# A change to a kernel

A Trainium2 kernel in raw Bass. Each change is traced through the code before it is run; then its result is given, and at the end why.

## The reference

~~~python
import numpy as np
import jax
import jax.numpy as jnp
def _softmax(x, axis=-1):
    return jax.nn.softmax(x, axis=axis)
def _gelu(x):
    return jax.nn.gelu(x, approximate=True)
def _silu(x):
    return jax.nn.silu(x)
def _sigmoid(x):
    return jax.nn.sigmoid(x)
def _layernorm(x, axis=-1, eps=1e-05):
    m = jnp.mean(x, axis=axis, keepdims=True)
    v = jnp.var(x, axis=axis, keepdims=True)
    return (x - m) / jnp.sqrt(v + eps)
def _scatter_add(tgt, idx, src, axis=0):
    return tgt.at[idx].add(src)
def _segment_sum(src, seg, n):
    return jax.ops.segment_sum(src, seg, n)
kernel_name = 'mk_prb_d1_jaxref_r2_d10c29'
def setup_inputs(seed: int=0):
    np.random.seed(seed)
    _w = jnp.asarray
    def _L0_attn_setup():
        import jax, jax.numpy as jnp
        import numpy as np
        B, S, D, H = (4, 1024, 512, 16)
        HD = D // H
        key = jax.random.key(seed)
        ks = jax.random.split(key, 5)
        s = 1.0 / np.sqrt(D)
        return {'x': jax.random.normal(ks[0], (B, S, D), dtype=jnp.float32), 'W_attn': jax.random.normal(ks[1], (D, 3 * D), dtype=jnp.float32) * s, 'b_attn': jnp.zeros((3 * D,), dtype=jnp.float32), 'W_proj': jax.random.normal(ks[2], (D, D), dtype=jnp.float32) * s, 'b_proj': jnp.zeros((D,), dtype=jnp.float32)}
    _L0_attn_in = _L0_attn_setup()
    def _L0_ffn_setup():
        import jax, jax.numpy as jnp
        import numpy as np
        BLOCK = 16
        _GRID = jnp.array([0.0, 0.5, 1.0, 1.5, 2.0, 3.0, 4.0, 6.0], dtype=jnp.float32)
        _MID = jnp.array([0.25, 0.75, 1.25, 1.75, 2.5, 3.5, 5.0], dtype=jnp.float32)
        def fp4_quant_dequant(x):
            shape = x.shape
            xb = x.reshape(shape[:-1] + (shape[-1] // BLOCK, BLOCK))
            scale = jnp.max(jnp.abs(xb), axis=-1, keepdims=True) / 6.0
            scale = jnp.maximum(scale, jnp.float32(1e-12))
            xn = xb / scale
            idx = jnp.searchsorted(_MID, jnp.abs(xn))
            q = _GRID[idx] * jnp.sign(xn) * scale
            return q.reshape(shape)
        def fp4_linear(x, w):
            xq = fp4_quant_dequant(x)
            wq = fp4_quant_dequant(w)
            return jnp.einsum('bsk,nk->bsn', xq, wq)
        key = jax.random.key(seed)
        k1, k2, k3, k4 = jax.random.split(key, 4)
        H, I = (512, 1408)
        x = jax.random.normal(k1, (4, 2048, H), dtype=jnp.float32)
        w_gate = jax.random.normal(k2, (I, H), dtype=jnp.float32) * 0.02
        w_up = jax.random.normal(k3, (I, H), dtype=jnp.float32) * 0.02
        w_down = jax.random.normal(k4, (H, I), dtype=jnp.float32) * 0.02
        return {'x': x, 'w_gate': w_gate, 'w_up': w_up, 'w_down': w_down}
    _L0_ffn_in = _L0_ffn_setup()
    _d = {'L0_attn_x': _L0_attn_in['x'], 'L0_attn_W_attn': _L0_attn_in['W_attn'], 'L0_attn_b_attn': _L0_attn_in['b_attn'], 'L0_attn_W_proj': _L0_attn_in['W_proj'], 'L0_attn_b_proj': _L0_attn_in['b_proj'], 'L0_ffn_w_gate': _L0_ffn_in['w_gate'], 'L0_ffn_w_up': _L0_ffn_in['w_up'], 'L0_ffn_w_down': _L0_ffn_in['w_down']}
    _x0 = _d['L0_attn_x']
    _d['L0_attn_x'] = jax.random.normal(jax.random.fold_in(jax.random.key(seed), 1), (8, 1024, 512), dtype=_x0.dtype)
    del _x0
    return _d
def reference(L0_attn_x, L0_attn_W_attn, L0_attn_b_attn, L0_attn_W_proj, L0_attn_b_proj, L0_ffn_w_gate, L0_ffn_w_up, L0_ffn_w_down):
    def _L0_attn_ref(x, W_attn, b_attn, W_proj, b_proj):
        import jax, jax.numpy as jnp
        import numpy as np
        B, S, D, H = (4, 1024, 512, 16)
        HD = D // H
        Bx, Sx, Dx = x.shape
        qkv = x @ W_attn + b_attn
        q, k, v = jnp.split(qkv, 3, axis=-1)
        q = q.reshape(Bx, Sx, H, HD).transpose(0, 2, 1, 3)
        k = k.reshape(Bx, Sx, H, HD).transpose(0, 2, 1, 3)
        v = v.reshape(Bx, Sx, H, HD).transpose(0, 2, 1, 3)
        att = jnp.einsum('bhqd,bhkd->bhqk', q, k) * HD ** (-0.5)
        causal = jnp.tril(jnp.ones((Sx, Sx), dtype=bool))
        att = jnp.where(causal[None, None], att, -jnp.inf)
        att = jax.nn.softmax(att, axis=-1)
        y = jnp.einsum('bhqk,bhkd->bhqd', att, v)
        y = y.transpose(0, 2, 1, 3).reshape(Bx, Sx, Dx)
        return y @ W_proj + b_proj
    def _L0_ffn_ref(x, w_gate, w_up, w_down):
        import jax, jax.numpy as jnp
        import numpy as np
        BLOCK = 16
        _GRID = jnp.array([0.0, 0.5, 1.0, 1.5, 2.0, 3.0, 4.0, 6.0], dtype=jnp.float32)
        _MID = jnp.array([0.25, 0.75, 1.25, 1.75, 2.5, 3.5, 5.0], dtype=jnp.float32)
        def fp4_quant_dequant(x):
            shape = x.shape
            xb = x.reshape(shape[:-1] + (shape[-1] // BLOCK, BLOCK))
            scale = jnp.max(jnp.abs(xb), axis=-1, keepdims=True) / 6.0
            scale = jnp.maximum(scale, jnp.float32(1e-12))
            xn = xb / scale
            idx = jnp.searchsorted(_MID, jnp.abs(xn))
            q = _GRID[idx] * jnp.sign(xn) * scale
            return q.reshape(shape)
        def fp4_linear(x, w):
            xq = fp4_quant_dequant(x)
            wq = fp4_quant_dequant(w)
            return jnp.einsum('bsk,nk->bsn', xq, wq)
        gate = fp4_linear(x, w_gate)
        y = fp4_linear(x, w_up)
        h = jax.nn.silu(gate) * y
        return fp4_linear(h, w_down)
    x = L0_attn_x
    xn = _layernorm(x, axis=-1)
    x = x + _L0_attn_ref(xn, L0_attn_W_attn, L0_attn_b_attn, L0_attn_W_proj, L0_attn_b_proj) + _L0_ffn_ref(xn, L0_ffn_w_gate, L0_ffn_w_up, L0_ffn_w_down)
    return x
_drawn_inputs = setup_inputs
def setup_inputs(seed=0):
    import zlib
    import numpy as np
    out = dict(_drawn_inputs(seed))
    spreads = {'L0_attn_b_attn': (0.0, 0.1), 'L0_attn_b_proj': (0.0, 0.1)}
    factors = {}
    for name, (base, spread) in spreads.items():
        noise = np.random.default_rng([zlib.crc32(name.encode()), seed]).standard_normal(out[name].shape)
        drawn = base * np.exp(spread * noise) if base else spread * noise
        out[name] = jnp.asarray(drawn.astype(out[name].dtype))
    for name, factor in factors.items():
        out[name] = (out[name] * factor).astype(out[name].dtype)
    return out
~~~

## The kernel

This version passes the check below. Parts that the changes do not touch are left out, as marked.

~~~python
from contextlib import ExitStack
import concourse.bass as bass
from concourse import mybir
P = 128
ALU = mybir.AluOpType
ACT = mybir.ActivationFunctionType
AX = mybir.AxisListType
F32 = mybir.dt.float32
F32R = mybir.dt.float32r
BF16 = mybir.dt.bfloat16
HEADS = 16
EPS = 1e-5
# ... lines 13 to 17 left out
class Memory:
    def __init__(self, nc):
        self.nc, self.top, self.start = nc, -(-nc.sbuf_base // 32) * 32, {}
    def after(self, name, shape, dt=F32):
        self.start[name] = self.top
        size = 4 if dt in (F32, F32R) else 2
        for n in shape[1:]:
            size *= n
        self.top += -(-size // 32) * 32
        return self.nc.alloc_sbuf_tensor_at(name, shape, dt, offset=self.start[name])
    def over(self, name, shape, dt, below, skip=0):
        return self.nc.alloc_sbuf_tensor_at(name, shape, dt, offset=self.start[below] + skip)
# ... lines 30 to 36 stand in the diff
    ST = S // P
    HG = P // HD
    G = HEADS // HG
    PAIRS = HEADS // 2
    HP = 2 * HD
    QC = 512
    NQ = S // QC
    PER = QC // P
    NQK = 2 * G * NQ
# ... lines 46 to 50 left out
    NPARTS = sum(len(parts) for parts in PARTS)
    PART0 = [sum(len(parts) for parts in PARTS[:kt]) for kt in range(ST + 1)]
# ... lines 53 to 55 left out
    for kt in range(RINGED - 1):
        PT0[kt] = 2 * P * sum(ST - k for k in range(kt))
    PT0[RINGED - 1] = PT0[1]
    PT_COLS = 2 * P * sum(ST - k for k in range(RINGED - 1))
    TAIL0 = {kt: 2 * P * sum(ST - k for k in range(RINGED, kt)) for kt in range(RINGED, ST)}
    TAIL = 2 * P * sum(ST - k for k in range(RINGED, ST))
# ... lines 62 to 65 left out
    SUMS = sum(summed(p) for p in range(PAIRS))
    TILES = 2 * ST
    TILE = [(h, q) for h in range(2) for t in range(ST // 2) for q in (ST // 2 + t, ST // 2 - 1 - t)]
    SHARE = [2, 3, 3, 2, 2, 2, 2, 0]
    M_UNIT = 2
    EARLY = TILES - sum(SHARE[:M_UNIT + 1])
    DEN_UNIT = 1
    Y_UNIT = ST - 1
    def beside(p, u):
        first = TILES + EARLY + p * TILES + sum(SHARE[:u])
        return [divmod(n, TILES) for n in range(first, first + SHARE[u]) if n < PAIRS * TILES]
    AHEAD = 2 * NQ
    QK = [(g, r, c) for c in range(NQ) for g in range(AHEAD // 2) for r in range(2)]
# ... lines 79 to 85 stand in the diff
    DN = {use: i for i, use in enumerate(DENSE)}
    ND = len(DENSE)
    assert NQ == 2 and XR == PER and AHEAD == ST - XR and len(QK) == NQK and len(PROJ) == NQK + ST + ST - XR
    assert ND % 2 == 0 and (PAIRS * NPARTS) % ST_RING == 0
    F = w_gate.shape[0]
# ... lines 91 to 97 stand in the diff
        return ctx.enter_context(nc.semaphore(name))
    norm_stats = sb("norm_stats", [P, B * ST, 2])
    wa = sb("wa", [P, 2, KC, 3 * D], F32R)
    stack01 = sb("stack01", [P, 2, 4, S], F32R)
    arena = sb("arena", [P, 2, KC, S], F32R)
    stage = sb("stage", [P, 2, 2, QC])
    v = sb("v", [P, ST, D])
# ... lines 105 to 107 left out
    xs = sb("xs", [P, XR, D])
    yt = sb("yt", [P, G, S])
    wp = sb("wp", [P, KC, D])
    bqk = sb("bqk", [P, 2 * G])
    bvc = sb("bvc", [P, KC])
    bp = sb("bp", [P, D])
# ... lines 114 to 117 left out
    rob = sb("rob", [P, 4, D])
# ... lines 119 to 124 left out
    shared.xsc = sb("xsc", [P, 3, D // BLK])
# ... lines 126 to 163 left out
    den_copy = sem("a_den_copy")
    inv_in = sem("a_inv_in")
    last_inverted = sem("a_last_inverted")
    y_div = sem("a_y_div")
    res_in = [sem(f"a_res_in{i}") for i in range(2)]
# ... lines 169 to 175 stand in the diff
    q_full, q_hi, q_lo = sem("a_q_full"), sem("a_q_hi"), sem("a_q_lo")
    q_out = [sem(f"a_q_out{i}") for i in range(2)]
    wgu_in = sem("a_wgu_in")
    wd_in = sem("a_wd_in")
    ONE = 1
    LOOPED = [*x_in, bn_part, bn_tile, var_eps, rstd, normed, kept, d_full, t_full, t_hi, t_lo, qk_hi, qk_lo, *qk_out,
              v_done, *stack_in, s_full, s_max, m_full, m_hi, m_lo, m_in, st_full, st_exp, pv_done, summed_up, den_full,
              den_copy, den_in, inverted, last_inverted, inv_out, inv_in, y_div, *res_in, o_res, o_sum, *o_out,
# ... lines 184 to 190 stand in the diff
        s = p % SLOTS
        return stack01[:, s] if s < 2 else arena[:, s - 2]
    def bank(kind, i):
        return ps_dense[:, DN[kind, i] % 2]
# ... lines 195 to 197 left out
    def v_head(t, p, h):
        first = (2 * p + h) * HD
        return v[:, t, first:first + HD]
# ... lines 201 to 212 left out
    def y_rows(h, s):
        first = (h + 2 * s) * HD
        return slice(first, first + HD)
# ... lines 216 to 222 left out
        return ps_dense[:, 1] if p % 2 == 0 else ps_y[:, :]
    def den_bank(p):
        return ps_dense[:, 0] if p < PAIRS - 1 else ps_s[:, 0:QC]
    NDEN = PAIRS - 1
# ... lines 227 to 239 stand in the diff
        eng.wait_ge(d_full, ONE + b * ND + DN[kind, i] + 1)
    def x_bank(t):
        return ps_st[:, t % ST_RING]
    HALVES = [(use, half) for use in PROJ for half in (0, 1)][-3 - TILES:-3]
    FIRST = {half: n for n, half in enumerate(HALVES)}
    NEEDS = {("QK", i): (c + 1) * PER for i, (_, _, c) in enumerate(QK)}
    NEEDS.update({("V", t): t + 1 for t in range(ST)})
    def batches(eng, body):
# ... lines 248 to 253 stand in the diff
                sp.wait_ge(w_lo, k - 1)
            sp.dma_start(w_stage(k), w_attn[k * P:(k + 1) * P, :]).then_inc(w_load[k % 2], DMA)
        rows = w_proj.rearrange("(k p) n -> p k n", p=P)
        sp.dma_start(wp[:, :, :], rows).then_inc(b_load, DMA)
        sp.dma_start(bqk[:, :], b_attn[0:2 * D].rearrange("(g p) -> p g", p=P),
                     allow_slow_non_contiguous=True).then_inc(b_load, DMA)
        sp.dma_start(bvc[:, :], b_attn[2 * D:3 * D].rearrange("(g p) -> p g", p=P),
                     allow_slow_non_contiguous=True).then_inc(b_load, DMA)
        sp.dma_start(bp[:, :], b_proj.unsqueeze(0).to_broadcast([P, D])).then_inc(b_load, DMA)
# ... lines 263 to 265 left out
        sp.dma_start(ones_scratch.rearrange("o (t n) -> (o t) n", n=HD), ones[0:2 * S // HD, :]).then_inc(ones_out, DMA)
        sp.wait_ge(ones_out, DMA)
        def load_x(b, t):
            sp.wait_ge(t_hi, ONE + b * ST + max(t - XR + 1, 0))
# ... lines 270 to 286 stand in the diff
            def stack_loads(p):
                g, o = p * 2 // HG, p * 2 % HG * HD
                loads = [(stack(p)[j * HD:(j + 1) * HD, 2 * r:2 * r + 2],
                          qk_scratch[r, part, g, o:o + HP].rearrange("(h d) n -> d h n", h=2))
                         for r, parts in ((0, (0, 1, 0)), (1, (0, 0, 1))) for j, part in enumerate(parts)]
                loads.append((stack(p)[KS:KM, 2:4], ones_scratch.unsqueeze(1).to_broadcast([2, 2, S])))
# ... lines 293 to 300 left out
            loaded = sp.snap(ONE + b * (PAIRS // SLOTS) * LOADS * DMA)
            for s in range(SLOTS):
                sp.wait_ge(stack_in[s], loaded)
            waiting = stack_loads(0) + stack_loads(1)
            for i, (g, r, c) in enumerate(QK):
# ... lines 306 to 312 stand in the diff
                for _ in range(LOADS_AFTER.get(i, 0)):
                    load(*waiting.pop(0))
                if i == 6:
                    store_unit(0)
                    if final:
# ... lines 318 to 324 stand in the diff
            later = stack_loads(2) + stack_loads(3)
            sp.wait_ge(v_done, ONE + b * ST + ST)
            load(*later.pop(LOADS - 1))
            sent = sp.snap(ONE + b * (NQK // 2) * DMA + (NQK // 2) * DMA)
# ... lines 329 to 332 left out
            def den_rows(p):
                sp.wait_ge(den_copy, ONE + b * NDEN + p + 1)
                for r in range(2 * 2):
                    rows = QC // den.shape[1]
                    sp.dma_start(den[r * rows:(r + 1) * rows, :],
                                 dn[r * HD:r * HD + 1].rearrange("o (a k) -> o a k", k=den.shape[1])).then_inc(den_in, DMA)
            def spread(p):
                sp.wait_ge(inverted, ONE + b * NDEN + p + 1)
                sp.dma_start(inv_scratch.rearrange("h (a k) -> (h a) k", k=den.shape[1]), inv[:, :]).then_inc(inv_out, DMA)
                sp.wait_ge(inv_out, ONE + b * NDEN * DMA + (p + 1) * DMA)
                for r in range(2 * 2):
                    sp.dma_start(ob[r * HD:(r + 1) * HD, 0],
                                 inv_scratch[r // 2, r % 2 * QC:(r % 2 + 1) * QC].unsqueeze(0).to_broadcast([HD, QC]))\
                      .then_inc(inv_in, DMA)
            for p in range(PAIRS):
# ... lines 348 to 353 left out
                if p == PAIRS - 3:
                    if final:
                        shared.load_first(sp)
# ... lines 357 to 359 left out
                if p + SLOTS < PAIRS:
                    sp.wait_ge(st_exp, ONE + b * PAIRS * NPARTS + (p + 1) * NPARTS)
                    for args in stack_loads(p + SLOTS):
                        load(*args)
# ... lines 364 to 370 stand in the diff
        pool.memset(causal[:, :], 0.0)
        pool.memset(mx[:, :], 0.0).then_inc(zeroed, 1)
        pool.memset(eps[:, :], EPS)
        pool.memset(mhalf[:, :], -0.5)
# ... lines 375 to 390 left out
        def body(b, final):
            for t in range(XR, ST):
                inv_std(b, t)
            def x_and_bias(t):
                pool.wait_ge(res_in[t % 2], ONE + b * (ST // 2) * DMA + (t // 2 + 1) * DMA)
                nc.gpsimd.tensor_tensor(res[:, t % 2], res[:, t % 2], bp[:, :], ALU.add).then_inc(o_res, 1)
            def sum_up(p, kt):
                pool.wait_ge(st_exp, ONE + b * PAIRS * NPARTS + p * NPARTS + PART0[kt + 1])
                if kt > 1:
                    pool.wait_ge(summed_up, ONE + b * SUMS + p * RINGED + kt)
                both = stage[:, :, :, :].rearrange("p h a n -> p h (a n)")
                cols = slice(kt * P, S)
                if kt == 0:
                    nc.gpsimd.tensor_tensor(both[:, :, 0:P], exps(0)[:, :, 0:P], ones[:, 0:1].unsqueeze(2).to_broadcast([P, 2, P]),
                                            ALU.mult).then_inc(summed_up, 1)
                elif kt == 1:
                    nc.gpsimd.tensor_tensor(both[:, :, cols], exps(0)[:, :, cols], exps(1), ALU.add).then_inc(summed_up, 1)
                else:
                    nc.gpsimd.tensor_tensor(both[:, :, cols], both[:, :, cols], exps(kt), ALU.add).then_inc(summed_up, 1)
            for i in range(2):
                pool.wait_ge(qk_out[i], ONE + b * (NQK // 2) * DMA + (NQK // 2) * DMA)
            for p in range(PAIRS):
                if p == PAIRS - 1 and not final:
                    inv_std(b + 1, 0, XR)
                if p:
                    pool.wait_ge(den_full, ONE + b * PAIRS + p)
                for kt in SUM_ORDER[:summed(p)]:
                    sum_up(p, kt)
            pool.wait_ge(bias_sum, 1)
            for t in range(ST):
                x_and_bias(t)
        batches(pool, body)
    def vector(dve):
        for k in range(KC):
# ... lines 425 to 428 left out
        for k in range(KC):
# ... lines 430 to 442 left out
        def low_of_x(b, t):
            dve.wait_ge(t_hi, ONE + b * ST + t + 1)
            cols = slice(t * P, (t + 1) * P)
            nc.vector.tensor_tensor(arena[:, 1, :, cols], x_bank(t).rearrange("p (k n) -> p k n", k=KC),
# ... lines 447 to 455 left out
        def body(b, final):
# ... lines 457 to 482 left out
            def divide(p):
# ... lines 484 to 488 left out
                first = p % 2 * HP
                for s in range(2):
                    rows = slice(s * HP, (s + 1) * HP)
                    nc.vector.tensor_tensor(by_tile(yt[first:first + HP, p // 2])[:, s::2], by_tile(y_bank(p)[rows]),
# ... lines 493 to 500 left out
                nc.vector.tensor_tensor(ob[:, k % 2], bank("P", k), res[:, k % 2], ALU.add).then_inc(o_sum, 1)
            def low_of_qk(i):
                g, r, c = QK[i]
                dve.wait_ge(qk_hi, ONE + b * NQK + i + 1)
                nc.vector.scalar_tensor_tensor(out=stage[:, i % 2, 1].bitcast(F32R), in0=bank("QK", i),
# ... lines 506 to 508 left out
            def v_of(t):
                filled(dve, b, "V", t)
                nc.vector.tensor_copy(v[:, t], bank("V", t)).then_inc(v_done, 1)
            def link(n, step, ins):
                ins.then_inc(q_chain, 1)
                dve.wait_ge(q_chain, ONE + n * LINKS + step)
            def wide(a):
                return a.unsqueeze(2).to_broadcast([P, NB, BLK])
# ... lines 517 to 523 stand in the diff
                link(n, 2, nc.vector.tensor_scalar(sc[:, 1], sc[:, 0], 1.0 / 6.0, MIN_SCALE, ALU.mult, ALU.max))
                link(n, 3, nc.vector.reciprocal(sc[:, 2], sc[:, 1]))
# ... lines 526 to 532 stand in the diff
                nc.vector.scalar_tensor_tensor(out=d, in0=a, scalar=1.5 * ROUND, in1=d, op0=ALU.max,
                                               op1=ALU.subtract).then_inc(q_d, 1)
# ... lines 535 to 541 stand in the diff
                                        ALU.subtract).then_inc(q_lo, 1)
            def keep():
                dve.wait_ge(rstd, ONE + b * ST + ST)
                nc.vector.tensor_copy(norm_stats[:, bass.ds(b * ST, ST), :], mv[:, :, :]).then_inc(kept, 1)
            aside = {("QK", 0): [(stats, b, 4)], ("QK", 1): [(norm, b, 4), (stats, b, 5)],
                     ("QK", 2): [(norm, b, 5), (stats, b, 6)], ("QK", 3): [(norm, b, 6), (stats, b, 7)],
                     ("V", 0): [(norm, b, 7), (keep,)]}
            for use in PROJ:
                kind, i = use
                if (use, 0) in FIRST:
                    row_max(0, FIRST[use, 0])
                if (use, 1) in FIRST:
                    row_max(0, FIRST[use, 1])
                {"T": lambda t: low_of_x(b, t), "QK": low_of_qk, "V": v_of}[kind](i)
                for step, *args in aside.get(use, []):
                    step(*args)
                if use == ("V", 2):
                    scale_unit(0)
                if use == ("QK", 4):
                    round_unit(0)
                if use == ("QK", 5):
# ... lines 563 to 578 stand in the diff
            for n in range(EARLY):
                row_max(1, n)
            for p in range(PAIRS):
                for u in range(ST):
                    tiles = beside(p, u)
# ... lines 584 to 595 left out
                    if p == PAIRS - 1 and u == M_UNIT:
                        if final:
                            shared.quantise_first(dve)
# ... lines 599 to 609 left out
            else:
                shared.low_of_first(dve)
# ... lines 612 to 626 left out
        batches(dve, body)
    def scalar(act):
        for k in range(KC):
            act.wait_ge(w_load[k % 2], (k // 2 + 1) * DMA)
            nc.scalar.activation(wa[:, 0, k], w_stage(k), ACT.Copy).then_inc(w_hi, 1)
        act.wait_ge(w_lo, KC)
        act.wait_ge(b_load, 4 * DMA)
        def high_of_x(b, t):
            act.wait_ge(t_full, ONE + b * ST + t + 1)
            nc.scalar.activation(arena[:, 0, :, t * P:(t + 1) * P],
# ... lines 637 to 673 stand in the diff
                if kind != "QK":
                    continue
                g, r, _ = QK[i]
                act.wait_ge(qk_out[i % 2], ONE + b * (NQK // 2) * DMA + (i // 2) * DMA)
                filled(act, b, "QK", i)
                nc.scalar.activation(stage[:, i % 2, 0].bitcast(F32R), bank("QK", i), ACT.Identity,
                                     bias=bqk[:, r * G + g:r * G + g + 1]).then_inc(qk_hi, 1)
            def load(k):
                t = OUT[k]
                act.wait_ge(o_sum, ONE + b * ST + max(k - 1, 0))
                act.dma_start(res[:, k % 2], x[b, t * P:(t + 1) * P, :]).then_inc(res_in[k % 2], DMA)
            for i in range(2):
                act.wait_ge(q_out[i], ONE + (slot_turns(b, 2 + i) + (i == 0 and final)) * 2 * DMA)
# ... lines 687 to 698 stand in the diff
                    if kt == RINGED - 1:
                        act.wait_ge(pv_done, ONE + b * PAIRS * ST + p * ST + 2)
                        act.wait_ge(summed_up, ONE + b * SUMS + p * RINGED + FREED[1])
                    elif kt < RINGED and p:
# ... lines 703 to 716 left out
            act.wait_ge(den_full, ONE + b * PAIRS + PAIRS)
            for k in range(2):
                load(k)
            if not final:
# ... lines 721 to 730 stand in the diff
                act.wait_ge(o_sum, ONE + b * ST + k + 1)
                act.dma_start(acc[b, t * P:(t + 1) * P, :], ob[:, k % 2]).then_inc(o_out[k % 2], DMA)
                if k + 2 < ST:
                    load(k + 2)
                if k == 0:
                    magnitudes(one)
                if k == 2:
                    magnitudes(two)
                if k == 3:
                    high_of_unit(one)
                if k == 5:
                    high_of_unit(two)
# ... lines 743 to 749 stand in the diff
        pe.wait_ge(consts, 2)
        for k in range(KC):
            pe.wait_ge(bias_cols, k + 1)
            last = nc.tensor.matmul(ps_y[:, :], yt[:, k, 0:P], wp[:, k, :], start=k == 0, stop=k == KC - 1)
        last.then_inc(bias_full, 1)
        def transpose_x(b, t):
            pe.wait_ge(t_lo, ONE + b * ST + max(t - ST_RING + 1, 0))
            pe.wait_ge(normed, ONE + b * ST + t + 1)
            for k in range(KC):
# ... lines 759 to 763 left out
        def body(b, final):
            def emptied(kind, i):
                n = DN[kind, i] - 2
# ... lines 767 to 770 left out
                s, per = {"QK": (qk_lo, NQK), "V": (v_done, ST), "P": (o_sum, ST)}[k]
                pe.wait_ge(s, ONE + b * per + j + 1)
            def split_product(use, left, right):
                terms = [(k, lh, rh) for k in range(KC) for lh, rh in ((0, 0), (0, 1), (1, 0))]
                for n, (k, lh, rh) in enumerate(terms):
                    if n == len(terms) // 2 and (use, 0) in FIRST:
                        scores(0, FIRST[use, 0])
                        mask_scores(0, FIRST[use, 0])
                    last = nc.tensor.matmul(bank(*use), left(lh, k), right(rh, k), start=n == 0, stop=n == len(terms) - 1)
                last.then_inc(d_full, 1)
                if (use, 1) in FIRST:
                    scores(0, FIRST[use, 1])
                    mask_scores(0, FIRST[use, 1])
            def scores(p, n):
# ... lines 785 to 787 left out
                if n == 0:
                    pe.wait_ge(stack_in[p % SLOTS], ONE + b * (PAIRS // SLOTS) * LOADS * DMA
                               + (p // SLOTS + 1) * LOADS * DMA)
                if (n == 0 and p == 1) or (n == 1 and p > 1):
                    pe.wait_ge(m_lo, ONE + b * PAIRS + p)
                if p > 1 and n == EARLY + sum(SHARE[:DEN_UNIT]) + 1:
# ... lines 794 to 802 left out
                h, q = TILE[n]
                nc.tensor.matmul(scores_bank(p, n)[:, q * P:(q + 1) * P], identb[:, :], causal[:, :], start=False,
                                 stop=True).then_inc(s_full, 1)
            def maxima(p):
# ... lines 807 to 813 stand in the diff
                    last = nc.tensor.transpose(ps_y[:, k * P:(k + 1) * P], unit_space[i % 2][:, 1, k * P:(k + 1) * P],
                                               ident[:, :])
                last.then_inc(q_full, 1)
            def transposed_scores(p, kt, i):
# ... lines 818 to 840 left out
            def denominators(p):
                pe.wait_ge(summed_up, ONE + b * SUMS + p * RINGED + summed(p))
                if p + 2 < PAIRS:
                    pe.wait_ge(s_max, ONE + b * PAIRS * TILES + (p + 2) * TILES + EARLY + sum(SHARE[:DEN_UNIT]))
# ... lines 845 to 857 left out
            for use in PROJ:
                kind, i = use
                if kind == "T":
                    transpose_x(b, i)
                    continue
                emptied(*use)
                if NEEDS[use] > split:
                    split = NEEDS[use]
                    pe.wait_ge(t_lo, ONE + b * ST + split)
                if kind == "QK":
                    g, r, c = QK[i]
                    split_product(use, lambda l, k: wa[:, l, k, r * D + g * P:r * D + (g + 1) * P],
                                  lambda l, k: arena[:, l, k, c * QC:(c + 1) * QC])
                else:
                    split_product(use, lambda l, k: arena[:, l, k, i * P:(i + 1) * P],
# ... lines 873 to 881 stand in the diff
            pe.wait_ge(v_done, ONE + b * ST + ST)
            for n in range(EARLY):
                scores(1, n)
                mask_scores(1, n)
# ... lines 886 to 926 left out
            else:
                shared.transpose_first(pe)
# ... lines 929 to 931 left out
                    last = nc.tensor.matmul(bank("P", k), yt[:, g, t * P:(t + 1) * P], wp[:, g, :],
                                            start=g == 0, stop=g == G - 1)
# ... lines 934 to 954 left out
        batches(pe, body)
    def all_quantised(eng):
        for i in range(2):
            eng.wait_ge(q_out[i], ONE + (UNITS + 1 - i) // 2 * 2 * DMA)
    def all_added(eng):
        for i in range(2):
            eng.wait_ge(o_out[i], ONE + B * (ST // 2) * DMA)
    def projected(eng):
        eng.wait_ge(o_sum, ONE + B * ST)
    def x_read(eng):
        eng.wait_ge(t_lo, ONE + B * ST)
    shared.norm_stats, shared.ident = norm_stats, ident
    shared.wgu_in, shared.wd_in = wgu_in, wd_in
    shared.all_quantised, shared.all_added, shared.projected, shared.x_read = all_quantised, all_added, projected, x_read
    return sync, gpsimd, vector, scalar, tensor
def feed_forward(nc, ctx, memory, shared, x, F, acc, wq, out):
    N, D = x.shape
    KC, FC = D // P, F // P
    NT = N // P
    CH = [(f, min(512, F - f)) for f in range(0, F, 512)]
    TR = [(f, min(8, FC - f)) for f in range(0, FC, 8)]
    assert len(CH) == 3 and len(TR) == 2
    X_AT = FC * 3 * 2 // 3
    DMA = 16
    def sem(name):
        return ctx.enter_context(nc.semaphore(name))
    over = memory.over
    wgu = over("wgu", [P, 2, 2 * FC, D], F32R, "wa")
    wd = over("wd", [P, 2, FC, D], F32R, "arena", 2 * 2 * FC * D * 4 - 2 * KC * 3 * D * 4 - 2 * 4 * 2 * D * 4)
    xqt = over("xqt", [P, 2, KC, P], F32R, "v", 3 * D * 2 * 4)
    xt = over("xt", [P, D], F32, "xs")
    xq = over("xq", [P, D], F32, "xs", D * 4)
    xa = over("xa", [P, D], F32, "xs", 2 * D * 4)
    xd = over("xd", [P, D], F32, "xs", 3 * D * 4)
# ... lines 989 to 993 left out
    hqt = over("hqt", [P, 2, FC, P], F32R, "yt")
    at = over("at", [P, D], F32, "yt", 2 * FC * P * 4)
    ot = over("ot", [P, D], F32, "yt", 2 * FC * P * 4 + D * 4)
    silu = over("silu", [P, 3, 512], F32, "wp")
    ident, norm_stats, xsc = shared.ident, shared.norm_stats, shared.xsc
    shared.wd = wd
    ps = ctx.enter_context(nc.psum_tensor("f_ps", [P, 3, 2, 512], F32))
    ps_o = ctx.enter_context(nc.psum_tensor("f_ps_o", [P, D], F32))
# ... lines 1002 to 1015 left out
    def wide(a):
        return a.unsqueeze(2).to_broadcast([P, a.shape[1], BLK])
    LINKS = 5
    def quantise(chain, base, src, t, d, a, sc, scaled, absed, abs_value, done, free=lambda: None,
# ... lines 1020 to 1031 left out
        aside()
        nc.vector.wait_ge(absed, abs_value)
        link(nc.vector.scalar_tensor_tensor(out=d, in0=a, scalar=1.5 * ROUND, in1=t, op0=ALU.max, op1=ALU.add))
        nc.vector.scalar_tensor_tensor(out=d, in0=a, scalar=1.5 * ROUND, in1=d, op0=ALU.max,
                                       op1=ALU.subtract).then_inc(done[0], 1)
# ... lines 1037 to 1050 stand in the diff
            sp.dma_start(xt[:, :], x[bass.ds(t * P, P), :]).then_inc(x_in, DMA)
        def load_acc(t):
            sp.dma_start(at[:, :], acc[bass.ds(t * P, P), :]).then_inc(a_in, DMA)
        def store(t):
            sp.wait_ge(o_add, t + 1)
# ... lines 1056 to 1062 stand in the diff
        load_acc(0)
        for t in range(2, 4):
            sp.wait_ge(x_t, t)
            load_x(t)
        with sp.Fori(4, NT) as t:
# ... lines 1068 to 1076 left out
    def load_first(sp):
        shared.x_read(sp)
        sp.dma_start(xt[:, :], x[0:P, :]).then_inc(x_in, DMA)
    shared.load_first = load_first
    def quantise_x(dve, t):
# ... lines 1082 to 1084 left out
        nc.vector.tensor_scalar(xd[:, :], xt[:, :], norm_stats[:, bass.ds(t, 1), 0], norm_stats[:, bass.ds(t, 1), 1],
# ... lines 1086 to 1089 left out
    def low_of_x(dve, t):
        dve.wait_ge(xt_hi, t + 1)
        nc.vector.tensor_tensor(xqt[:, 1], ps[:, 2, 0].rearrange("p (k n) -> p k n", k=KC),
                                xqt[:, 0].bitcast(F32), ALU.subtract).then_inc(xt_lo, 1)
    def vector(dve):
# ... lines 1095 to 1115 left out
        def step(t, first=False, second=False, last=False):
            if not first:
# ... lines 1118 to 1120 left out
            if not first and not second:
                add(t - 2)
            if not first:
# ... lines 1124 to 1130 left out
        shared.all_quantised(dve)
        step(0, first=True)
        step(1, second=True)
        with dve.Fori(2, NT - 1) as t:
# ... lines 1135 to 1141 left out
    shared.quantise_first = lambda dve: quantise_x(dve, 0)
    shared.low_of_first = lambda dve: low_of_x(dve, 0)
# ... lines 1144 to 1146 left out
    def high_of_x(act, t):
        act.wait_ge(xt_full, t + 1)
        nc.scalar.activation(xqt[:, 0], ps[:, 2, 0].rearrange("p (k n) -> p k n", k=KC), ACT.Copy).then_inc(xt_hi, 1)
    shared.abs_first = lambda act: abs_x(act, 0)
    shared.high_of_first = lambda act: high_of_x(act, 0)
    def scalar(act):
# ... lines 1153 to 1164 left out
        def step(t, first=False, last=False):
            if not first:
# ... lines 1167 to 1169 left out
            if not first:
# ... lines 1171 to 1177 left out
        step(0, first=True)
        with act.Fori(1, NT - 1) as t:
# ... lines 1180 to 1184 left out
    def transpose_x(pe, t):
        pe.wait_ge(x_q, t + 1)
        for k in range(KC):
            last = nc.tensor.transpose(ps[:, 2, 0, k * P:(k + 1) * P], xq[:, k * P:(k + 1) * P], ident[:, :])
        last.then_inc(xt_full, 1)
    shared.transpose_first = lambda pe: transpose_x(pe, 0)
    def tensor(pe):
# ... lines 1192 to 1197 left out
        def gate_up(t, c):
            f, n = CH[c]
            for gu in range(2):
                terms = [(k, a, b) for k in range(KC) for a, b in ((0, 0), (0, 1), (1, 0))]
                for i, (k, a, b) in enumerate(terms):
                    last = nc.tensor.matmul(ps[:, [0, 1, 1][c], gu, 0:n].rearrange("p (j n) -> p j n", n=P), xqt[:, a, k],
                                            wgu[:, b, gu * FC + f // P:gu * FC + (f + n) // P, k * P:(k + 1) * P],
                                            start=i == 0, stop=i == len(terms) - 1)
            last.then_inc(gu_full, 1)
        def down(t, next_x=False):
            terms = [(k, a, b) for k in range(FC) for a, b in ((0, 0), (0, 1), (1, 0))]
            for i, (k, a, b) in enumerate(terms):
                if next_x and i == X_AT:
                    transpose_x(pe, t + 2)
                last = nc.tensor.matmul(ps_o[:, :], hqt[:, a, k], wd[:, b, k], start=i == 0, stop=i == len(terms) - 1)
            last.then_inc(o_full, 1)
        def step(t, first=False, second=False, last=False):
            pe.wait_ge(xt_lo, t + 1)
# ... lines 1216 to 1222 stand in the diff
            gate_up(t, 1)
            if not first:
                pe.wait_ge(h_q, t)
                transpose_h(t - 1, 0)
# ... lines 1227 to 1230 left out
            if first:
                transpose_x(pe, t + 1)
            else:
                pe.wait_ge(ht_lo, t * 2)
                if second:
                    pe.wait_ge(shared.wd_in, DOWN_LOADS * DMA)
                    shared.projected(pe)
# ... lines 1238 to 1240 left out
        step(0, first=True)
        step(1, second=True)
        with pe.Fori(2, NT - 1) as t:
# ... lines 1244 to 1253 left out
def layer(nc, x, w_attn, b_attn, w_proj, b_proj, w_gate, w_up, w_down, out):
    B, S, D = x.shape
    groups = D // P
    with ExitStack() as ctx:
        qk_scratch = nc.dram_tensor("qk_scratch", (2, 2, groups, P, S), F32).ap()
# ... lines 1259 to 1271 stand in the diff
        def _(sp):
            attend[0](sp)
            feed[0](sp)
        @block.gpsimd
        def _(pool):
            attend[1](pool)
        @block.vector
        def _(dve):
# ... lines 1280 to 1282 left out
        def _(act):
# ... lines 1284 to 1286 left out
        def _(pe):
# ... lines 1288 to 1291 left out
def kernel(**inputs):
# ... lines 1293 to 1298 left out
    for name in _INS:
        a = _np.ascontiguousarray(inputs[name])
        arrays[f"in_{name}"] = a
        args.append(nc.dram_tensor(f"in_{name}", a.shape, _mybir.dt.from_np(a.dtype), kind="ExternalInput").ap())
    shape = tuple(inputs["L0_attn_x"].shape)
    args.append(nc.dram_tensor("out_0", shape, _mybir.dt.float32, kind="ExternalOutput").ap())
# ... lines 1305 to 1307 left out
~~~

## The check

Each version is built for the chip and then run in the instruction-level simulator with its race detector on. The run must end, and the outputs must be finite and agree with the reference within bounds. A version can fail by a data race, a semaphore race, a deadlock, NaN or inf, wrong values, a read of memory that it has not written, or a refusal by the build. The simulator fills memory that was never written with NaN and refuses most reads of bytes that still belong to an earlier tile.

## Change 1, to the kernel above

~~~diff
--- before.py
+++ after.py
@@ -30,7 +30,7 @@
 class Shared:
     pass
 def attention(nc, ctx, banks, memory, shared, x, w_attn, b_attn, w_proj, b_proj, w_gate, w_up, w_down, qk_scratch, ones_scratch,
-              inv_scratch, acc, raw, wq):
+              inv_scratch, acc, wq):
     B, S, D = x.shape
     HD = D // HEADS
     KC = D // P
@@ -79,7 +79,7 @@
     QK += [(g, r, c) for g in range(AHEAD // 2, G) for r in range(2) for c in range(NQ)]
     GROUP0 = max(i for i, (g, _, _) in enumerate(QK) if g == 0) + 1
     OUT = [*range(ST // 2, ST), *range(ST // 2)]
-    PROJ = """QK0 QK1 QK2 T4 QK3 T5 V0 T6 V1 T7 V2 QK4 QK5 V3 QK6 V4 QK7 V5
+    PROJ = """QK0 QK1 QK2 T4 QK3 T5 V0 T6 V1 T7 V2 QK4 QK5 V3 V4 V5 QK6 QK7
               QK8 QK9 QK10 QK11 QK12 QK13 QK14 QK15 V6 V7""".split()
     PROJ = [(use.rstrip("0123456789"), int(use.lstrip("TQKV"))) for use in PROJ]
     DENSE = [use for use in PROJ if use[0] != "T"] + [("P", k) for k in range(ST)]
@@ -91,7 +91,10 @@
     FC = F // P
     UNITS = 3 * FC
     PER_BATCH = 4
-    assert UNITS == B * PER_BATCH + 1 and D == KC * P and PER_BATCH == 4
+    GATE, UP, DOWN = range(3)
+    LEFT = [(UP, FC - 1), *((DOWN, u) for u in range(B - 1, FC))]
+    REST = [(0, FC - B + 1, GATE, B - 1), (FC - B + 1, B - 1, UP, 2 * (B - 1) - FC)]
+    assert UNITS == B * PER_BATCH + 1 and D == KC * P and PER_BATCH == 4 and len(LEFT) == PER_BATCH + 1
     NB = D // BLK
     sb = memory.after
     def sem(name):
@@ -169,7 +172,6 @@
     o_res = sem("a_o_res")
     o_sum = sem("a_o_sum")
     o_out = [sem(f"a_o_out{i}") for i in range(2)]
-    q_raw = sem("a_q_raw")
     q_in = [sem(f"a_q_in{i}") for i in range(2)]
     q_chain = sem("a_q_chain")
     q_t, q_abs, q_d, q_q = sem("a_q_t"), sem("a_q_abs"), sem("a_q_d"), sem("a_q_q")
@@ -184,7 +186,7 @@
               *q_in, q_chain, q_t, q_abs, q_d, q_q, q_full, q_hi, q_lo, *q_out]
     DMA = 16
     LOADS = 7
-    LOADS_AFTER = {6: 5, 7: 2, **{i: 1 for i in range(9, NQK)}}
+    LOADS_AFTER = {GROUP0 - 1: LOADS, **{i: 1 for i in range(9, NQK)}}
     def w_stage(k):
         return pt[:, (k % 2) * 3 * D:(k % 2 + 1) * 3 * D]
     def stack(p):
@@ -227,13 +229,20 @@
     unit_space = [pt[:, i * 5 * D:(i + 1) * 5 * D].rearrange("p (a n) -> p a n", a=5) for i in range(2)]
     unit_scales = [pt[:, 10 * D + i * 3 * NB:10 * D + (i + 1) * 3 * NB].rearrange("p (a n) -> p a n", a=3) for i in range(2)]
     LINKS = 5
-    def unit_of(b, final, i):
-        if not final:
-            return b * PER_BATCH + i, b * PER_BATCH + i
-        return b * PER_BATCH + i, [b * PER_BATCH, b * PER_BATCH + 1, UNITS - 1, b * PER_BATCH + 2, b * PER_BATCH + 3][i]
+    def turn(b, i):
+        return b * PER_BATCH + i
+    def unit_of(b, rest, i):
+        if rest is None:
+            return LEFT[i]
+        matrix, first = rest
+        return [(GATE, b), (DOWN, b), (UP, b), (matrix, b + first)][i]
+    def weights(matrix, u):
+        if matrix == DOWN:
+            return w_down.rearrange("(r p) f -> p r f", p=P)[:, :, bass.ds(u * P, P)]
+        return [w_gate, w_up][matrix][bass.ds(u * P, P), :]
     def slot_turns(b, i):
         return b * (PER_BATCH // 2) + i // 2
-    DOWN_READY = [(0, 0, UNITS - 3 - 2 * FC), (1, FC - 1, 1)]
+    DOWN_READY = FC - 2
     def beside_projection(final):
         return (3, 4) if final else (2, 3)
     def filled(eng, b, kind, i):
@@ -248,6 +257,11 @@
         with eng.Fori(0, B - 1) as b:
             body(b, False)
         body(B - 1, True)
+    def batches_and_rest(eng, body):
+        for first, end, matrix, unit in REST:
+            with eng.Fori(first, end) as b:
+                body(b, False, (matrix, unit - first))
+        body(B - 1, True, None)
     def sync(sp):
         for k in range(KC):
             if k >= 2:
@@ -270,17 +284,20 @@
             sp.dma_start(xs[:, t % XR], x[b, t * P:(t + 1) * P, :]).then_inc(x_in[t % XR], DMA)
         for t in range(XR):
             load_x(0, t)
-        def body(b, final):
+        def body(b, final, rest):
             for t in range(XR, ST):
                 load_x(b, t)
             def load_unit(i):
-                sp.dma_start(unit_space[i % 2][:, 0], raw[unit_of(b, final, i)[1]]).then_inc(q_in[i % 2], DMA)
+                matrix, u = unit_of(b, rest, i)
+                space = unit_space[i % 2][:, 0]
+                if matrix == DOWN:
+                    space = space.rearrange("p (r n) -> p r n", n=P)
+                sp.dma_start(space, weights(matrix, u)).then_inc(q_in[i % 2], DMA)
             def store_unit(i):
-                n, unit = unit_of(b, final, i)
-                sp.wait_ge(q_lo, ONE + n + 1)
+                matrix, u = unit_of(b, rest, i)
+                sp.wait_ge(q_lo, ONE + turn(b, i) + 1)
                 for half in range(2):
-                    sp.dma_start(wq[half, :, unit], unit_space[i % 2][:, 3 + half]).then_inc(q_out[i % 2], DMA)
-            sp.wait_ge(q_raw, 6 * DMA)
+                    sp.dma_start(wq[half, :, matrix * FC + u], unit_space[i % 2][:, 3 + half]).then_inc(q_out[i % 2], DMA)
             sp.wait_ge(q_lo, ONE + b * PER_BATCH)
             for i in range(2):
                 load_unit(i)
@@ -306,7 +323,7 @@
                 sp.wait_ge(qk_lo, ONE + b * NQK + i + 1)
                 sp.dma_start(qk_scratch[r, :, g, :, c * QC:(c + 1) * QC].rearrange("l p n -> p l n"),
                              stage[:, i % 2].bitcast(F32)).then_inc(qk_out[i % 2], DMA)
-                if i == GROUP0:
+                if i == GROUP0 - 1:
                     sent = sp.snap(ONE + b * (NQK // 2) * DMA + GROUP0 // 2 * DMA)
                     for h in range(2):
                         sp.wait_ge(qk_out[h], sent)
@@ -318,7 +335,7 @@
                         load_unit(2)
                 if i == 7:
                     store_unit(1)
-                if i == 9 and final:
+                if i == 11 and final:
                     store_unit(2)
             assert not waiting
             maxima(0)
@@ -364,7 +381,7 @@
             sp.wait_ge(den_full, ONE + b * PAIRS + PAIRS)
             for i in beside_projection(final):
                 load_unit(i)
-        batches(sp, body)
+        batches_and_rest(sp, body)
     def gpsimd(pool):
         pool.memset(ident[:, :], 0.0)
         pool.memset(identb[:, :], 0.0)
@@ -517,7 +534,7 @@
             def in_blocks(a):
                 return a.rearrange("p (n k) -> p n k", k=BLK)
             def scale_unit(i):
-                n, _ = unit_of(b, final, i)
+                n = turn(b, i)
                 w, t, sc = unit_space[i % 2][:, 0], unit_space[i % 2][:, 1], unit_scales[i % 2]
                 dve.wait_ge(q_in[i % 2], ONE + (slot_turns(b, i) + 1) * DMA)
                 link(n, 1, nc.vector.tensor_reduce(sc[:, 0], in_blocks(w), axis=AX.X, op=ALU.max, apply_absolute_value=True))
@@ -526,7 +543,7 @@
                 link(n, 4, nc.vector.tensor_scalar(sc[:, 2], sc[:, 2], TIE, None, ALU.mult))
                 nc.vector.tensor_tensor(in_blocks(t), in_blocks(w), wide(sc[:, 2]), ALU.mult).then_inc(q_t, 1)
             def round_unit(i):
-                n, _ = unit_of(b, final, i)
+                n = turn(b, i)
                 d, t, a, sc = *(unit_space[i % 2][:, k] for k in range(3)), unit_scales[i % 2]
                 dve.wait_ge(q_abs, ONE + n + 1)
                 link(n, 5, nc.vector.scalar_tensor_tensor(out=d, in0=a, scalar=1.5 * ROUND, in1=t, op0=ALU.max, op1=ALU.add))
@@ -535,7 +552,7 @@
                 dve.wait_ge(q_d, ONE + n + 1)
                 nc.vector.tensor_tensor(in_blocks(t), in_blocks(d), wide(sc[:, 1]), ALU.mult).then_inc(q_q, 1)
             def low_of_unit(i):
-                n, _ = unit_of(b, final, i)
+                n = turn(b, i)
                 dve.wait_ge(q_out[i % 2], ONE + slot_turns(b, i) * 2 * DMA)
                 dve.wait_ge(q_hi, ONE + n + 1)
                 nc.vector.tensor_tensor(unit_space[i % 2][:, 4].bitcast(F32R), ps_y[:, :], unit_space[i % 2][:, 3],
@@ -563,16 +580,16 @@
                     scale_unit(1)
                 if use == ("V", 3):
                     round_unit(1)
-                if use == ("QK", 6):
+                if use == ("V", 4):
                     low_of_unit(0)
-                if use == ("QK", 7):
+                if use == ("V", 5):
                     low_of_unit(1)
                 if final:
-                    if use == ("V", 4):
+                    if use == ("QK", 7):
                         scale_unit(2)
-                    if use == ("V", 5):
+                    if use == ("QK", 8):
                         round_unit(2)
-                    if use == ("QK", 9):
+                    if use == ("QK", 10):
                         low_of_unit(2)
                 if use == PROJ[-2]:
                     split_max(0)
@@ -637,37 +654,31 @@
                                  x_bank(t).rearrange("p (k n) -> p k n", k=KC), ACT.Copy).then_inc(t_hi, 1)
         for t in range(XR):
             high_of_x(0, t)
-        act.dma_start(raw[0:FC].rearrange("u p n -> (u p) n"), w_gate).then_inc(q_raw, DMA)
-        act.dma_start(raw[FC:2 * FC].rearrange("u p n -> (u p) n"), w_up).then_inc(q_raw, DMA)
-        for r in range(KC):
-            act.dma_start(raw[2 * FC:UNITS, :, r * P:(r + 1) * P],
-                          w_down[r * P:(r + 1) * P].rearrange("p (u n) -> u p n", n=P)).then_inc(q_raw, DMA)
-        def body(b, final):
+        def body(b, final, rest):
             def magnitudes(i):
-                n, _ = unit_of(b, final, i)
+                n = turn(b, i)
                 act.wait_ge(q_t, ONE + n + 1)
                 nc.scalar.activation(unit_space[i % 2][:, 2], unit_space[i % 2][:, 1], ACT.Abs, scale=ROUND).then_inc(q_abs, 1)
             def high_of_unit(i):
-                n, _ = unit_of(b, final, i)
+                n = turn(b, i)
                 act.wait_ge(q_out[i % 2], ONE + slot_turns(b, i) * 2 * DMA)
                 act.wait_ge(q_full, ONE + n + 1)
                 nc.scalar.activation(unit_space[i % 2][:, 3].bitcast(F32R), ps_y[:, :], ACT.Copy).then_inc(q_hi, 1)
             def store_unit(i):
-                n, unit = unit_of(b, final, i)
-                act.wait_ge(q_lo, ONE + n + 1)
+                matrix, u = unit_of(b, rest, i)
+                act.wait_ge(q_lo, ONE + turn(b, i) + 1)
                 for half in range(2):
-                    act.dma_start(wq[half, :, unit], unit_space[i % 2][:, 3 + half]).then_inc(q_out[i % 2], DMA)
+                    act.dma_start(wq[half, :, matrix * FC + u], unit_space[i % 2][:, 3 + half]).then_inc(q_out[i % 2], DMA)
             for kind, i in PROJ:
                 if (kind, i) == ("QK", 4):
                     magnitudes(0)
                 if (kind, i) == ("QK", 6):
                     magnitudes(1)
                     high_of_unit(0)
-                if (kind, i) == ("QK", 7):
                     high_of_unit(1)
-                    if final:
-                        magnitudes(2)
-                if (kind, i) == ("QK", 9) and final:
+                if (kind, i) == ("QK", 8) and final:
+                    magnitudes(2)
+                if (kind, i) == ("QK", 10) and final:
                     high_of_unit(2)
                 if kind == "T":
                     high_of_x(b, i)
@@ -687,12 +698,9 @@
             if final:
                 act.wait_ge(v_done, ONE + b * ST + ST)
                 act.wait_ge(qk_lo, ONE + b * NQK + NQK)
-                shared.load_gate_up(act, 0)
             for p in range(PAIRS):
-                if final and p == PAIRS - 2:
-                    shared.load_gate_up(act, 1)
-                if final and p == PAIRS - 1:
-                    shared.load_gate_up(act, 2)
+                if final:
+                    shared.load_gate_up(act, p)
                 for kt in range(ST):
                     if final and p == PAIRS - 1 and kt == RINGED:
                         shared.abs_first(act)
@@ -721,10 +729,9 @@
                 for t in range(XR):
                     high_of_x(b + 1, t)
             else:
-                for n, first, units in DOWN_READY:
-                    for half in range(2):
-                        act.dma_start(shared.wd[:, half, first:first + units].bitcast(F32),
-                                      wq[half, :, 2 * FC + first:2 * FC + first + units]).then_inc(wd_in, DMA)
+                for half in range(2):
+                    act.dma_start(shared.wd[:, half, 0:DOWN_READY].bitcast(F32),
+                                  wq[half, :, 2 * FC:2 * FC + DOWN_READY]).then_inc(wd_in, DMA)
                 shared.high_of_first(act)
             one, two = beside_projection(final)
             for k, t in enumerate(OUT):
@@ -743,7 +750,7 @@
                 if k == 6:
                     store_unit(one)
             store_unit(two)
-        batches(act, body)
+        batches_and_rest(act, body)
     def tensor(pe):
         pe.wait_ge(w_lo, KC)
         pe.wait_ge(b_load, 4 * DMA)
@@ -807,7 +814,7 @@
                 pe.wait_ge(s_max, ONE + b * PAIRS * TILES + (p + 1) * TILES)
                 nc.tensor.transpose(maxima_bank(p), mx[:, :], ident[:, :]).then_inc(m_full, 1)
             def transpose_unit(i):
-                n, _ = unit_of(b, final, i)
+                n = turn(b, i)
                 pe.wait_ge(q_lo, ONE + n)
                 pe.wait_ge(q_q, ONE + n + 1)
                 for k in range(KC):
@@ -873,9 +880,9 @@
                                   lambda l, k: wa[:, l, k, 2 * D:3 * D])
                 if use == ("V", 3):
                     transpose_unit(0)
-                if use == ("V", 4):
+                if use == ("V", 5):
                     transpose_unit(1)
-                if use == ("QK", 8) and final:
+                if use == ("QK", 9) and final:
                     transpose_unit(2)
                 if use == PROJ[-2]:
                     maxima(0)
@@ -1037,14 +1044,13 @@
         nc.vector.wait_ge(done[0], done[1])
         nc.vector.tensor_tensor(blocks(t), blocks(d), wide(sc[:, 1]), ALU.mult).then_inc(done[2], 1)
     x_d, h_d = sem("f_x_d"), sem("f_h_d")
-    PIECES = [[(0, 0, 2 * FC), (1, 0, 2)], [(1, 2, 16)], [(1, 18, 4)]]
-    GATE_UP_LOADS = sum(len(piece) for piece in PIECES)
-    DOWN_LOADS = 6
+    PIECES = [(0, 0, 5), (0, 5, 5), (0, 10, 5), (0, 15, 7), (1, 0, 2), (1, 2, 8), (1, 10, 8), (1, 18, 4)]
+    DOWN_LOADS = 4
     assert 2 * FC == 22 and FC == 11
-    def load_gate_up(act, n):
-        for half, first, units in PIECES[n]:
-            act.dma_start(wgu[:, half, first:first + units].bitcast(F32),
-                          wq[half, :, first:first + units]).then_inc(shared.wgu_in, DMA)
+    def load_gate_up(act, p):
+        half, first, units = PIECES[p]
+        act.dma_start(wgu[:, half, first:first + units].bitcast(F32),
+                      wq[half, :, first:first + units]).then_inc(shared.wgu_in, DMA)
     shared.load_gate_up = load_gate_up
     def sync(sp):
         def load_x(t):
@@ -1056,7 +1062,7 @@
             sp.dma_start(out[bass.ds(t * P, P), :], ot[:, :]).then_inc(o_out, DMA)
         shared.all_quantised(sp)
         for half in range(2):
-            sp.dma_start(wd[:, half, FC - 3:FC - 1].bitcast(F32), wq[half, :, 3 * FC - 3:3 * FC - 1]).then_inc(shared.wd_in, DMA)
+            sp.dma_start(wd[:, half, FC - 2:FC].bitcast(F32), wq[half, :, 3 * FC - 2:3 * FC]).then_inc(shared.wd_in, DMA)
         sp.wait_ge(x_t, 1)
         load_x(1)
         shared.all_added(sp)
@@ -1216,7 +1222,7 @@
             if not first:
                 pe.wait_ge(ht_lo, t * 2 - 2)
             if first:
-                pe.wait_ge(shared.wgu_in, GATE_UP_LOADS * DMA)
+                pe.wait_ge(shared.wgu_in, len(PIECES) * DMA)
             gate_up(t, 0)
             if not first:
                 pe.wait_ge(h_mul, t * 3)
@@ -1259,13 +1265,12 @@
         ones_scratch = nc.dram_tensor("ones_scratch", (2, S), F32).ap()
         inv_scratch = nc.dram_tensor("inv_scratch", (2, S), F32).ap()
         acc = nc.dram_tensor("acc_scratch", (B, S, D), F32).ap()
-        raw = nc.dram_tensor("raw_scratch", (3 * (w_gate.shape[0] // P), P, D), F32).ap()
         wq = nc.dram_tensor("wq_scratch", (2, P, 3 * (w_gate.shape[0] // P), D), F32).ap()
         flat = "b s d -> (b s) d"
         memory, shared = Memory(nc), Shared()
         with ExitStack() as banks:
             attend = attention(nc, ctx, banks, memory, shared, x, w_attn, b_attn, w_proj, b_proj, w_gate, w_up, w_down,
-                               qk_scratch, ones_scratch, inv_scratch, acc, raw, wq)
+                               qk_scratch, ones_scratch, inv_scratch, acc, wq)
         feed = feed_forward(nc, ctx, memory, shared, x.rearrange(flat), w_gate.shape[0], acc.rearrange(flat), wq, out.rearrange(flat))
         block = ctx.enter_context(nc.Block())
         @block.sync
~~~

### Trace

1. The hunks in order.
- `attention` loses `raw`.
- `PROJ`: V4 and V5 move ahead of QK6 and QK7.
- New `LEFT`, `REST`, `GATE/UP/DOWN` and a length assert.
- `q_raw` is removed.
- `LOADS_AFTER` becomes 7 at GROUP0-1, then 1 each from 9.
- `turn`, a new `unit_of`, `weights`, `DOWN_READY`.
- `batches_and_rest` is used by SP and ACT.
- SP: loads come straight from the weights, stores go to `wq[half, :, matrix*FC+u]`, the `q_raw` wait goes, GROUP0-1 is the gate, and the third store is at 11.
- DVE: unit steps move to V4, V5, QK7, QK8, QK10.
- ACT: the raw copies go, magnitudes and highs move, gate/up loads run once per pair, the wd load goes from four DMAs to two.
- PE: the unit transposes move.
- Feed-forward: 8 `PIECES`, `DOWN_LOADS` 4, last two wd units on SP.
- `layer` drops `raw`.

2. Constants. B=8, S=1024, D=512, F=1408, so FC=11, UNITS=33, ST=8, KC=4, PAIRS=8, NQK=16. The assert holds: 33 = 8*4+1 and `len(LEFT)` = 1 + (11-7) = 5.

3. PROJ length: QK0 to QK15 (16), V0 to V7 (8), T4 to T7 (4) = 28 = NQK+ST+4. HALVES covers indices 37 to 52 of 56, from the second half of QK8 to the first half of V6. NEEDS for V4 and V5 is 5 and 6 tiles, after T4 and T5 in PE order.

4. Stack loads. QK starts (0,0,0),(0,1,0),(1,0,0),(1,1,0),(0,0,1),(0,1,1). The last g=0 entry is 5, so GROUP0=6. At i=5, six stores have been issued, three per parity, and `sent` asks 3*DMA on each. That is reachable and full. `LOADS_AFTER` gives 7 + 7 = 14 = two pairs of 7, so `assert not waiting` holds. PE needs `stack_in[0]` first after QK8, while SP issues those loads at i=5. No cycle here.

5. Can the moved unit steps deadlock? Unit 0: DVE scales at V2; ACT `magnitudes(0)` before QK4; DVE rounds at QK4; PE transposes after V3; ACT `high_of_unit(0)` before QK6; DVE `low_of_unit(0)` at V4. ACT reaches that point after QK5 and `magnitudes(1)`, which need PE's QK5, SP's stores of QK1 and QK3, and DVE's `scale_unit(1)` at QK5. Unit 1: DVE scales at QK5; ACT magnitudes before QK6; DVE rounds at V3; PE `transpose_unit(1)` after V5 waits `q_lo >= ONE+n`, met by the low at V4; V5's bank waits only for V3. ACT high 1 follows before QK6, and DVE low 1 at V5. Each waited step lies earlier in its own stream.

6. Unit 2 in the final batch: `load_unit(2)` after SP i=6, DVE scale at QK7, ACT magnitudes before QK8, DVE round at QK8, PE transpose after QK9, ACT high before QK10, DVE low at QK10, SP store at 11. QK9's bank needs QK7 emptied, done in `low_of_qk(7)`. The `q_out[0]` wait in high and low is met by `store_unit(0)` at SP i=6. This chain closes.

7. Down operand: `w_down` as "(r p) f -> p r f", columns u*128, gives [128,4,128]; `space` is rearranged to [128,4,128]. The old `raw` placed the same elements at `r*P`. Blocks of 16 stay along f. Direct reads of an input remove the need for `q_raw`.

8. Which units are written to `wq`? For b in 0..6, i=0,1,2 give GATE b, DOWN b, UP b. `LEFT` gives UP 10 and DOWN 7,8,9,10. DOWN is complete: 0..10.

9. `REST` first entry: (0, 11-8+1=4, GATE, 7). `body(b, False, (matrix, unit - first))` passes (GATE, 7), and `unit_of` returns `b + first` = 7,8,9,10 for b=0..3. GATE is complete.

10. `REST` second entry: (4, 7, UP, 2*7-11=3). The call passes (UP, 3-4 = -1). `unit_of` returns `(matrix, b + first)` = UP 3, 4, 5 for b=4,5,6. Does something else cover UP 7, 8, 9? i=2 covers UP 0..6, LEFT only UP 10. The offset 3 already includes the loop start, and `unit - first` subtracts 4 again. So UP 3,4,5 are written twice, and UP 7,8,9 never: `wq` units 18, 19, 20 in both halves. Both SP's and ACT's `store_unit` use this mapping, and nothing else printed writes `wq`.

11. Do the second writes race? UP 3 is stored at b=3 i=2 (slot 0, third or fourth in `OUT`) and again at b=4 i=3. In b=4, `low_of_unit(0)` waits `q_out[0] >= ONE + 8*2*DMA`, which counts b=3's i=2 store in full. The `q_lo` chain then leads to the i=3 store. UP 4 and UP 5 repeat that pattern one batch later (first writes at b=4 and b=5). These writes are ordered and carry equal bytes, so step 10 gives no race.

12. Who reads units 18..20? `PIECES` (0,15,7) covers 15..21 of half 0 and (1,18,4) covers 18..21 of half 1. They land in `wgu`, and `gate_up` reads gu=1 at `FC + f//P`: chunk c=1 covers up units 4..7, chunk c=2 covers 8..10. `wq_scratch` is an internal DRAM tensor, so those bytes are the NaN fill. Unchecked, the matmuls would yield NaN for up columns 896..1279 of every token, then h and the down product, summed over all f, would be NaN in every output.

13. Piece placement, in bytes from `wa`. Half 0 is 22*2048 = 45056, half 1 units 0,1 end at 49152 = size of `wa`. Units 2..9 end at 65536 (stack slot 0), loaded at p=5 after p=4's exps; units 10..17 end at 81920 (slot 1), loaded at p=6 after p=5; units 18..21 take 8192 bytes of slot 2 at p=7 after p=6. ACT's earlier exps had to wait for PE's products, which complete in order. `wa` itself is protected by the `v_done` and `qk_lo` waits. Piece count 8 matches `len(PIECES)*DMA`.

14. wd: ACT loads units 0..8 in two DMAs, SP 9..10 in two, total 4 = `DOWN_LOADS`. DOWN 7 and 8 are LEFT 1 and 2; ACT's `q_out` waits ask slot 0 for 16 turns and slot 1 for 15 turns, counting both. SP's part follows `all_quantised`. This closes.

15. Weighing. Schedule, counts and overlays hold on the printed lines. The certain fault is the missing UP 7..9. The DMA copies unwritten scratch, and the visible sign should be NaN in `wgu` and the gate/up products; a report as an unwritten read is the alternative label. NaN is the forecast, on every schedule.

Verdict before the run: it produces NaN or inf (chance of passing: 3 in 100).

### Result

The version produced NaN or inf.

~~~text
NonfiniteError: wq_scratch has 196608 nan elements, 42.857142857142854%
~~~

## Trying a fix

Step 10 found it. The 196608 NaN elements are 3 units of P * D, UP 7 to 9; at 42.857% they are 3 of the 7 units in piece (0, 15, 7). `REST` must hold the unit at loop start, B - 1, because `unit - first` removes the start.

~~~diff
--- before.py
+++ after.py
@@ -94,5 +94,5 @@
     GATE, UP, DOWN = range(3)
     LEFT = [(UP, FC - 1), *((DOWN, u) for u in range(B - 1, FC))]
-    REST = [(0, FC - B + 1, GATE, B - 1), (FC - B + 1, B - 1, UP, 2 * (B - 1) - FC)]
+    REST = [(0, FC - B + 1, GATE, B - 1), (FC - B + 1, B - 1, UP, B - 1)]
     assert UNITS == B * PER_BATCH + 1 and D == KC * P and PER_BATCH == 4 and len(LEFT) == PER_BATCH + 1
     NB = D // BLK
~~~

For b = 4, 5, 6 the offset becomes 7 - 4 = 3, so `unit_of` gives UP 7, 8, 9 in SP's loads and ACT's stores alike. All 33 units are then written once, and no instruction or semaphore count changes. The remaining risk is a fault after the read that stopped the run: the later pieces over the stack slots, or the resplit `wd` loads. Their printed waits and totals of 8 and 4 agree. Chance of passing: 90 in 100.

The patched version passed the check.

The pass confirms that the shifted base was the fault and that no second fault lay behind it in this check. The patch cures it: each of the 33 units is written once, with no order added and no part of the change given up. No other printed table has the same slip: `LEFT` and the `GATE` entry of `REST` are right. The patched version was not run on a chip.

## Why change 1 failed

The deciding rule comes from the code: every unit of `wq` needs a store before a load reads it. Before the change, `unit_of` numbered the units as one flat run, `b * PER_BATCH + i`, with `UNITS - 1` put in for the last batch, so the map left no gap and no unit was stored twice.

A chip would be harmed too: it would use whatever that scratch held as three blocks of up weights (not run).

The trace in hindsight. The forecast was right, by the real cause. Step 10 decided it, and step 12 named the piece `(0, 15, 7)` that meets the unwritten units first.

Step 15 is false on place: "the visible sign should be NaN in `wgu` and the gate/up products". The message names `wq_scratch`, the source of the load. Its doubt between NaN and an unwritten-read label is settled for NaN.

The pass of the patched version shows that the moved unit steps, the per-pair loads and the overlays of steps 3 to 7, 13 and 14 hold together in the check. None of them was tested alone. The double stores of step 11 are absent from the patched version, so its pass says nothing of their order.

Step 11 also misplaces the first of them: "third or fourth in `OUT`" is false, since outside the last batch `store_unit(one)` with `one` = 2 is issued at `k == 6`, the seventh entry of `OUT`. Its ordering argument rests on the `q_out[0]` wait, so this slip does not touch it.

To carry over. When a change maps loop trips to work units through a base and an offset, evaluate the index at the first and last trip of each range and list the units written against the units loaded. Check in particular whether the table's offset already includes the loop start that the caller subtracts.
